# A change to a kernel

A Trainium2 kernel in Tile for eight cores. Each change is traced through the code before it is run; then its result is given, and at the end why.

## The inputs

From the reference program:

~~~python
kernel_name = 'mk_prb_d1_jaxref_r4_cb0548'
~~~

The reference program's inputs, by name, type and shape, before any split over the cores:

~~~text
L0_attn_hidden_states: bfloat16 [2, 4096, 256]
L0_attn_W_in: bfloat16 [256, 1288]
L0_attn_conv_w: bfloat16 [768, 4]
L0_attn_conv_b: bfloat16 [768]
L0_attn_dt_bias: bfloat16 [8]
L0_attn_A_log: bfloat16 [8]
L0_attn_D: bfloat16 [8]
L0_attn_rms_w: bfloat16 [512]
L0_attn_W_out: bfloat16 [512, 256]
L0_attn_ln_g: bfloat16 [256]
L0_attn_ln_b: bfloat16 [256]
L0_ffn_weight: bfloat16 [256, 256]
L0_ffn_aux_weight1: bfloat16 [256, 256]
L0_ffn_aux_weight2: bfloat16 [256, 256]
L0_ffn_bias: bfloat16 [256]
~~~

## The kernel

This version passes the check below.

~~~python
import numpy as np
import concourse.bass as bass
from concourse import mybir
from concourse.replica_groups import get_cc_xor_peer_info
F32 = mybir.dt.float32
BF16 = mybir.dt.bfloat16
ACT = mybir.ActivationFunctionType
ALU = mybir.AluOpType
ET = mybir.EngineType
PSUM = bass.MemoryType.PSUM
P = 128
NC = 8
T = P * NC
DM = 256
NH = 8
EPS = 1e-5
def input_shard_spec():
    return {}
def bc(ap, axis, n):
    return ap.unsqueeze(axis).to_broadcast(
        list(ap.shape[:axis]) + [n] + list(ap.shape[axis:])
    )
def heads(ap):
    return ap.rearrange("p (t q two) -> p t q two", t=4, two=2)
def per_head(ap):
    return ap.rearrange("p (t two) -> p t two", two=2).unsqueeze(2).to_broadcast([ap.shape[0], 4, 64, 2])
def kernel(tc, ins, outs):
    nc = tc.nc
    out = outs[0]
    pfx = "L0_attn_"
    hs = ins[pfx + "hidden_states"][:, :, :].rearrange("b t d -> (b t) d")
    w_in = ins[pfx + "W_in"]
    mask_tab = nc.inline_tensor(
        np.array([0, 1, 1, 1, 0, 1, 1, 1], dtype=np.float32).reshape(8, 1), name="halo_mask"
    )
    ecs_dram = nc.dram_tensor("ecs_dram", [64, P], BF16)
    import contextlib
    with contextlib.ExitStack() as st:
        cp = st.enter_context(tc.sbuf_pool(name="cp", bufs=1))
        wk = st.enter_context(tc.sbuf_pool(name="wk", bufs=2))
        ps_big = st.enter_context(tc.psum_pool(name="ps_big", bufs=3))
        ps_st = st.enter_context(tc.psum_pool(name="ps_st", bufs=2))
        ps_sm = st.enter_context(tc.psum_pool(name="ps_sm", bufs=2))
        ps_ms = st.enter_context(tc.psum_pool(name="ps_ms", bufs=1))
        srecv = cp.tile([P, 3, 528], BF16, name="srecv")
        recv = cp.tile([P, 7, NC, DM], BF16, name="recv")
        nc.vector.memset(srecv[:], 0.0)
        cc = st.enter_context(
            tc.collective(
                replica_groups=[list(range(8))],
                shared_outs=[srecv[:], recv[:]],
                sems=1 + NC,
            )
        )
        pid = nc.sync.partition_id()
        x_sb = cp.tile([P, NC + 1, DM], BF16, name="x_sb")
        xv = hs[bass.ds(pid * T, T), :].rearrange("(c p) d -> p c d", p=P)
        nc.sync.dma_start(out=x_sb[:, 0:4, :], in_=xv[:, 0:4, :])
        nc.sync.dma_start(out=x_sb[:, 4:8, :], in_=xv[:, 4:8, :])
        hp_ = nc.sync.snap((pid * T + (2 * 4096 - 3)) % (2 * 4096))
        nc.sync.dma_start(out=x_sb[0:3, NC, :], in_=hs[bass.ds(hp_, 3), :])
        hmask = cp.tile([P, 1], F32, name="hmask")
        nc.sync.dma_start(out=hmask[0:3, :], in_=mask_tab[bass.ds(pid, 1), :].to_broadcast([3, 1]))
        convw = cp.tile([P, 6, 2, 4], BF16, name="convw")
        cwv = ins[pfx + "conv_w"][:, :].rearrange("(t b c) k -> c t b k", b=2, c=64)
        w_sb = cp.tile([P, 2, 1288], BF16, name="w_sb")
        wv = w_in[:, :].rearrange("(k p) n -> p k n", p=P)
        for sh in range(2):
            nc.scalar.dma_start(out=convw[64 * sh:64 * sh + 64], in_=cwv)
        nc.scalar.dma_start(out=w_sb[:, :, 512:1288], in_=wv[:, :, 512:1288])
        alog = cp.tile([P, NH], BF16, name="alog")
        nc.scalar.dma_start(out=alog[:], in_=ins[pfx + "A_log"][:].unsqueeze(0).to_broadcast([P, NH]))
        dtb = cp.tile([P, NH], BF16, name="dtb")
        nc.scalar.dma_start(out=dtb[:], in_=ins[pfx + "dt_bias"][:].unsqueeze(0).to_broadcast([P, NH]))
        convb = cp.tile([P, 2], BF16, name="convb")
        nc.scalar.dma_start(out=convb[:], in_=ins[pfx + "conv_b"][512:768].rearrange("(t p) -> p t", p=P))
        cbx = cp.tile([P, 512], BF16, name="cbx")
        nc.vector.memset(cbx[:], 0.0)
        nc.sync.dma_start(out=cbx[0:1, :], in_=ins[pfx + "conv_b"][0:512].unsqueeze(0))
        dsb = cp.tile([P, NH], BF16, name="dsb")
        nc.sync.dma_start(out=dsb[:], in_=ins[pfx + "D"][:].unsqueeze(0).to_broadcast([P, NH]))
        nc.sync.dma_start(out=w_sb[:, :, 0:512], in_=wv[:, :, 0:512])
        ffw = cp.tile([P, 3, 2, DM], BF16, name="ffw")
        for i, nm in enumerate(["L0_ffn_weight", "L0_ffn_aux_weight1", "L0_ffn_aux_weight2"]):
            nc.sync.dma_start(out=ffw[:, i], in_=ins[nm][:, :].rearrange("(k p) n -> p k n", p=P))
        wo_sb = cp.tile([P, 4, DM], BF16, name="wo_sb")
        nc.sync.dma_start(out=wo_sb[:], in_=ins[pfx + "W_out"][:, :].rearrange("(k p) n -> p k n", p=P))
        rmsw = cp.tile([P, 4], BF16, name="rmsw")
        nc.sync.dma_start(out=rmsw[:], in_=ins[pfx + "rms_w"][:].rearrange("(t p) -> p t", p=P))
        g_bc = cp.tile([P, DM], BF16, name="g_bc")
        nc.sync.dma_start(out=g_bc[:], in_=ins[pfx + "ln_g"][:].unsqueeze(0).to_broadcast([P, DM]))
        b_bc = cp.tile([P, DM], BF16, name="b_bc")
        nc.sync.dma_start(out=b_bc[:], in_=ins[pfx + "ln_b"][:].unsqueeze(0).to_broadcast([P, DM]))
        fbias = cp.tile([P, DM], BF16, name="fbias")
        nc.vector.memset(fbias[:], 0.0)
        nc.sync.dma_start(out=fbias[0:1, :], in_=ins["L0_ffn_bias"][:].unsqueeze(0))
        ones = cp.tile([P, P], BF16, name="ones")
        nc.vector.memset(ones[:], 1.0)
        ident = cp.tile([P, P], BF16, name="ident")
        nc.gpsimd.affine_select(out=ident[:], in_=ones[:], pattern=[[-1, P]], compare_op=ALU.is_equal,
                                fill=0.0, base=0, channel_multiplier=1)
        triu = cp.tile([P, P], BF16, name="triu")
        nc.gpsimd.affine_select(out=triu[:], in_=ones[:], pattern=[[1, P]], compare_op=ALU.is_ge,
                                fill=0.0, base=0, channel_multiplier=-1)
        slow = cp.tile([P, P], BF16, name="slow")
        nc.gpsimd.affine_select(out=slow[:], in_=ones[:], pattern=[[-1, P]], compare_op=ALU.is_gt,
                                fill=0.0, base=0, channel_multiplier=1)
        e0 = cp.tile([P, P], BF16, name="e0")
        nc.gpsimd.affine_select(out=e0[:], in_=ones[:], pattern=[[0, P]], compare_op=ALU.is_equal,
                                fill=0.0, base=0, channel_multiplier=1)
        inv512 = cp.tile([P, 1], BF16, name="inv512")
        nc.vector.memset(inv512[:], 1.0 / 512.0)
        epsc = cp.tile([P, 1], F32, name="epsc")
        nc.vector.memset(epsc[:], EPS)
        dident = cp.tile([P, NH, P], BF16, name="dident")
        warm = ps_ms.tile([P, 512], F32, name="warm", tag="ms")
        wrhs = cp.tile([P, 512], BF16, name="wrhs")
        nc.vector.memset(wrhs[:], 0.0)
        for i in range(16):
            nc.tensor.matmul(warm[:], lhsT=ones[:], rhs=wrhs[:], start=True, stop=True)
        nc.scalar.preload_act_table_set("natural_log_exp_and_others")
        st.enter_context(tc.manual_schedule(engines={ET.Activation, ET.DVE, ET.PE}))
        st6 = cp.tile([P, NC + 1, 6], F32, name="st6")
        mv = cp.tile([P, NC + 1, 2], F32, name="mv")
        rstd = cp.tile([P, NC + 1], F32, name="rstd")
        nbias = cp.tile([P, NC + 1], F32, name="nbias")
        xn = cp.tile([P, NC + 1, DM], BF16, name="xn")
        xnT = cp.tile([P, 2, T], BF16, name="xnT")
        xnTh = cp.tile([P, 2, 4], BF16, name="xnTh")
        slot = [0, 1, 2, 3, 5, 6, 7, 8, 4]
        def rows(c):
            return slice(0, 3) if c == NC else slice(0, P)
        def ln_norm(eng, c):
            i, r = slot[c], rows(c)
            if eng is nc.scalar:
                eng.activation(xn[:, c, :], x_sb[:, c, :], ACT.Identity, bias=nbias[:, i:i + 1], scale=rstd[:, i:i + 1])
            else:
                eng.tensor_scalar(out=xn[r, c, :], in0=x_sb[r, c, :], scalar1=mv[r, i, 0:1],
                                  scalar2=rstd[r, i:i + 1], op0=ALU.subtract, op1=ALU.mult)
        def ln_bn(c):
            nc.vector.bn_stats(out=st6[rows(c), slot[c], :], in_=x_sb[rows(c), c, :])
        def ln_aggr(c):
            nc.vector.bn_aggr(out=mv[rows(c), slot[c], :], in_=st6[rows(c), slot[c], :])
        def ln_rstd(lo, hi):
            nc.scalar.activation(rstd[:, lo:hi], mv[:, lo:hi, 1], ACT.Ln, bias=epsc[:])
            nc.scalar.activation(rstd[:, lo:hi], rstd[:, lo:hi], ACT.Exp, scale=-0.5)
        def ln_nbias(lo):
            i = slot[lo]
            nc.vector.scalar_tensor_tensor(out=nbias[:, i + 3:i + 4], in0=mv[:, i + 3:i + 4, 0], scalar=-1.0,
                                           in1=rstd[:, i + 3:i + 4], op0=ALU.mult, op1=ALU.mult)
        def ln_apply(lo):
            ln_norm(nc.vector, lo)
            ln_norm(nc.scalar, lo + 3)
            ln_norm(nc.vector, lo + 1)
            ln_norm(nc.vector, lo + 2)
        def xn_transpose(hf):
            for k in range(2):
                pt = ps_sm.tile([P, 512], BF16, name="pt", tag="sm")
                for j in range(4):
                    nc.tensor.transpose(pt[:, j * P:(j + 1) * P], xn[:, hf * 4 + j, k * P:(k + 1) * P], ident[:])
                if k == 0:
                    nc.scalar.copy(xnT[:, k, hf * 512:(hf + 1) * 512], pt[:])
                else:
                    nc.vector.tensor_copy(xnT[:, k, hf * 512:(hf + 1) * 512], pt[:])
        def keep_warm(n):
            for _ in range(n):
                nc.tensor.matmul(warm[:], lhsT=ones[:], rhs=wrhs[:], start=True, stop=True)
        nc.vector.memset(mv[:, 4, :], 1.0)
        aexp = cp.tile([P, NH], F32, name="aexp")
        for c in range(4):
            ln_bn(c)
        for c in range(4):
            ln_aggr(c)
        ln_rstd(0, 4)
        ln_bn(4)
        ln_bn(5)
        ln_nbias(0)
        ln_apply(0)
        keep_warm(2)
        xn_transpose(0)
        keep_warm(2)
        cdiag = cp.tile([P, 6, 2, 2, 64], BF16, name="cdiag")
        order = [4, 0, 1, 2, 3]
        for ts in (slice(4, 6), slice(0, 2), slice(2, 4)):
            for sh in range(2):
                pr = slice(64 * sh, 64 * sh + 64)
                nc.gpsimd.affine_select(
                    out=cdiag[pr, ts].rearrange("p t b k c -> p (t b k) c"),
                    in_=convw[pr, ts].rearrange("p t b (k two) -> p (t b k) two", two=2)[:, :, sh:sh + 1].to_broadcast([64, 8, 64]),
                    pattern=[[0, 8], [-1, 64]], compare_op=ALU.is_equal, fill=0.0, base=0, channel_multiplier=1)
        pre = cp.tile([P, 6, T + 4], BF16, name="pre")
        act = cp.tile([P, 2, T], BF16, name="act")
        convbf = cp.tile([P, 2], F32, name="convbf")
        nc.vector.tensor_copy(convbf[:], convb[:])
        def pre_mm(hf, t, pool=None):
            pp = (pool or ps_big).tile([P, 512], F32, name="pp", tag="st" if pool else "big")
            for k in range(2):
                nc.tensor.matmul(pp[:], lhsT=w_sb[:, k, 512 + t * P:512 + (t + 1) * P],
                                 rhs=xnT[:, k, hf * 512:(hf + 1) * 512], start=(k == 0), stop=(k == 1))
            return pp
        def pre_evac(hf, t, eng, pp):
            dst = pre[:, t, 4 + hf * 512:4 + (hf + 1) * 512]
            if eng is nc.scalar:
                eng.copy(dst, pp[:])
            else:
                eng.tensor_copy(dst, pp[:])
        def pre_proj(hf, t, eng, pool=None):
            pre_evac(hf, t, eng, pre_mm(hf, t, pool))
        stk = cp.tile([P, 6, 2, T + 4], BF16, name="stk")
        def stack(ts, j0, j1, eng=nc.sync):
            for b in range(2):
                for sh in range(2):
                    eng.dma_start(out=stk[64 * sh:64 * sh + 64, ts, b, j0:j1],
                                  in_=pre[64 * b:64 * b + 64, ts, j0 + sh:j1 + sh])
        def conv(hf, t):
            pc = ps_big.tile([P, 512], F32, name="pc", tag="big")
            for p in range(2):
                for b in range(2):
                    nc.tensor.matmul(pc[64 * b:64 * b + 64, :], lhsT=cdiag[:, t, b, p, :],
                                     rhs=stk[:, t, b, 1 + 2 * p + hf * 512:1 + 2 * p + hf * 512 + 512],
                                     start=(p == 0), stop=(p == 1), skip_group_check=True)
            nc.scalar.activation(act[:, t - 4, hf * 512:(hf + 1) * 512], pc[:], ACT.Silu, bias=convbf[:, t - 4:t - 3])
        ecsb = cp.tile([P, NC, NH, P], BF16, name="ecsb")
        xtok = cp.tile([P, NC, 512], BF16, name="xtok")
        xdt = cp.tile([P, NC, 512], BF16, name="xdt")
        btok = cp.tile([P, NC, P], BF16, name="btok")
        sl = cp.tile([P, NC - 1, 512], BF16, name="sl")
        def b_tok(hf):
            pb = ps_sm.tile([P, 512], BF16, name="pb", tag="sm")
            for j in range(4):
                nc.tensor.transpose(pb[:, j * P:(j + 1) * P], act[:, 0, (hf * 4 + j) * P:(hf * 4 + j + 1) * P], ident[:])
            nc.scalar.copy(btok[:, hf * 4:hf * 4 + 4, :].rearrange("p c n -> p (c n)"), pb[:])
        def conv_x(c):
            px = ps_big.tile([P, 512], F32, name="px", tag="big")
            nc.tensor.matmul(px[:], lhsT=e0[:], rhs=cbx[:], start=True, stop=False, skip_group_check=True)
            for t in range(4):
                for b in range(2):
                    for p in range(2):
                        nc.tensor.matmul(px[:, t * P + 64 * b:t * P + 64 * b + 64],
                                         lhsT=stk[:, t, b, 1 + 2 * p + c * P:1 + 2 * p + (c + 1) * P],
                                         rhs=cdiag[:, t, b, p, :], start=False, stop=(p == 1), skip_group_check=True)
            nc.scalar.activation(xtok[:, c, :].rearrange("p (t q two) -> p t two q", t=4, two=2),
                                 px[:].rearrange("p (t two q) -> p t two q", t=4, two=2), ACT.Silu)
        xfs = {}
        def x_scale(c):
            xf = xfs[c] = wk.tile([P, 512], BF16, name="xf", bufs=4)
            nc.vector.tensor_tensor(out=heads(xf[:]), in0=heads(xtok[:, c, :]), in1=per_head(fdec[:, c, :]), op=ALU.mult)
            nc.gpsimd.tensor_tensor(out=heads(xdt[:, c, :]), in0=heads(xtok[:, c, :]), in1=per_head(dt[:, c, :]),
                                    op=ALU.mult)
        def state_chunk(c):
            xf = xfs.pop(c)
            pst = ps_st.tile([P, 512], F32, name="pst", tag="st")
            nc.tensor.matmul(pst[:], lhsT=btok[:, c, :], rhs=xf[:], start=True, stop=True)
            if c == 0:
                nc.scalar.copy(sl[:, 0, :], pst[:])
                return
            sn = sl[:, c, :] if c < NC - 1 else ssend[:, 0:512]
            sd = wk.tile([P, 512], BF16, name="sd")
            nc.vector.tensor_tensor(out=heads(sd[:]), in0=heads(sl[:, c - 1, :]), in1=per_head(dec[:, c, :]), op=ALU.mult)
            nc.vector.tensor_tensor(out=sn, in0=sd[:], in1=pst[:], op=ALU.add)
        zs = cp.tile([P, 4, T], BF16, name="zs")
        def z_proj(hf, t):
            pz = ps_sm.tile([P, 512], F32, name="pz", tag="sm")
            for k in range(2):
                nc.tensor.matmul(pz[:], lhsT=w_sb[:, k, t * P:(t + 1) * P], rhs=xnT[:, k, hf * 512:(hf + 1) * 512],
                                 start=(k == 0), stop=(k == 1))
            nc.scalar.activation(zs[:, t, hf * 512:(hf + 1) * 512], pz[:], ACT.Silu)
        fT = cp.tile([P, 2, DM], BF16, name="fT")
        uT = cp.tile([P, 2, DM], BF16, name="uT")
        fw = cp.tile([P, 2, DM], BF16, name="fw")
        def ffn_w(step):
            if step == 0:
                ptw = ps_sm.tile([P, 2, DM], BF16, name="ptw", tag="sm")
                for i in range(2):
                    for j in range(2):
                        nc.tensor.transpose(ptw[:, j, i * P:(i + 1) * P], ffw[:, 0, i, j * P:(j + 1) * P], ident[:])
                nc.scalar.copy(fT[:], ptw[:])
            elif step == 1:
                pu = ps_sm.tile([P, 2, DM], F32, name="pu", tag="sm")
                for e in range(2):
                    for k in range(2):
                        nc.tensor.matmul(pu[:, e, :], lhsT=ffw[:, 1, k, e * P:(e + 1) * P], rhs=fT[:, k, :],
                                         start=(k == 0), stop=(k == 1))
                nc.scalar.copy(uT[:], pu[:])
            else:
                pu2 = ps_sm.tile([P, 2, DM], F32, name="pu2", tag="sm")
                for i in range(2):
                    for k in range(2):
                        nc.tensor.matmul(pu2[:, i, :], lhsT=uT[:, k, i * P:(i + 1) * P], rhs=ffw[:, 2, k, :],
                                         start=(k == 0), stop=(k == 1))
                nc.scalar.copy(fw[:], pu2[:])
        tsum = cp.tile([P, NC, DM], BF16, name="tsum")
        def ffn(c):
            pf = ps_sm.tile([P, 2, DM], F32, name="pf", tag="sm")
            for j in range(2):
                nc.tensor.matmul(pf[:, j, :], lhsT=e0[:], rhs=fbias[:], start=True, stop=False)
                for k in range(2):
                    nc.tensor.matmul(pf[:, j, :], lhsT=xnT[:, k, (c + j) * P:(c + j + 1) * P], rhs=fw[:, k, :],
                                     start=False, stop=(k == 1))
            th = wk.tile([P, 2, DM], BF16, name="th", bufs=4)
            nc.scalar.activation(th[:], pf[:], ACT.Tanh)
            nc.gpsimd.tensor_tensor(out=tsum[:, c:c + 2], in0=tsum[:, c:c + 2], in1=th[:], op=ALU.add)
        gm = cp.tile([P, NC, P], BF16, name="gm")
        cdec = ecsb
        def g_half(hf):
            pg = ps_sm.tile([P, 4, P], F32, name="pg", tag="sm")
            for j in range(4):
                c = hf * 4 + j
                nc.tensor.matmul(pg[:, j, :], lhsT=act[:, 0, c * P:(c + 1) * P], rhs=act[:, 1, c * P:(c + 1) * P],
                                 start=True, stop=True)
            nc.vector.tensor_tensor(out=gm[:, hf * 4:hf * 4 + 4, :], in0=pg[:], in1=bc(triu[:], 1, 4), op=ALU.mult)
        def c_decay(c, eng=nc.vector):
            eng.tensor_tensor(out=cdec[:, c], in0=ecsb[:, c], in1=bc(act[:, 1, c * P:(c + 1) * P], 1, NH),
                                    op=ALU.mult)
        rmsf = cp.tile([P, 4], F32, name="rmsf")
        woc = cp.tile([P, 4, DM], BF16, name="woc")
        wst = cp.tile([P, 4, 6], F32, name="wst")
        wmv = cp.tile([P, 4, 2], F32, name="wmv")
        def wstats():
            nc.vector.tensor_copy(rmsf[:], rmsw[:])
            for t in range(4):
                nc.vector.bn_stats(out=wst[:, t, :], in_=wo_sb[:, t, :])
            for t in range(4):
                nc.vector.bn_aggr(out=wmv[:, t, :], in_=wst[:, t, :])
            for t in range(4):
                nc.vector.tensor_scalar(out=woc[:, t, :], in0=wo_sb[:, t, :], scalar1=wmv[:, t, 0:1],
                                        scalar2=rmsf[:, t:t + 1], op0=ALU.subtract, op1=ALU.mult)
        A, V = nc.scalar, nc.vector
        pre_proj(0, 0, A)
        ln_bn(NC)
        ln_aggr(NC)
        ln_rstd(4, 5)
        ln_bn(6)
        ln_bn(7)
        for c in (4, 5, 6, 7):
            ln_aggr(c)
        ln_rstd(5, 9)
        nc.vector.tensor_mul(rstd[0:3, 4:5], rstd[0:3, 4:5], hmask[0:3, :])
        ln_norm(nc.vector, NC)
        ln_nbias(4)
        ln_apply(4)
        pre_proj(0, 1, A)
        pre_proj(0, 2, V)
        p03 = pre_mm(0, 3, ps_st)
        p04 = pre_mm(0, 4, ps_st)
        pth = ps_sm.tile([P, 2, 4], BF16, name="pth", tag="sm")
        for k in range(2):
            nc.tensor.transpose(pth[:, k, 0:3], xn[0:3, NC, k * P:(k + 1) * P], ident[0:3, 0:3])
        nc.vector.tensor_copy(xnTh[:, :, 0:3], pth[:, :, 0:3])
        xn_transpose(1)
        php = ps_ms.tile([P, 6, 4], F32, name="php", tag="ms")
        for t in range(6):
            for k in range(2):
                nc.tensor.matmul(php[:, t, 0:3], lhsT=w_sb[:, k, 512 + t * P:512 + (t + 1) * P], rhs=xnTh[:, k, 0:3],
                                 start=(k == 0), stop=(k == 1))
        nc.vector.tensor_copy(pre[:, :, 1:4], php[:, :, 0:3])
        pre_evac(0, 3, V, p03)
        stack(slice(0, 4), 1, 515)
        pre_evac(0, 4, A, p04)
        dtp = ps_sm.tile([P, NC, NH], F32, name="dtp", tag="sm")
        for c in range(NC):
            for k in range(2):
                nc.tensor.matmul(dtp[:, c, :], lhsT=xnT[:, k, c * P:(c + 1) * P], rhs=w_sb[:, k, 1280:1288],
                                 start=(k == 0), stop=(k == 1))
        nc.scalar.activation(aexp[:], alog[:], ACT.Exp)
        ffn_w(0)
        dtr = cp.tile([P, NC, NH], F32, name="dtr")
        nc.vector.tensor_tensor(out=dtr[:], in0=dtp[:], in1=bc(dtb[:], 1, NC), op=ALU.add)
        dta = cp.tile([P, NC * NH], F32, name="dta")
        dtf = dtr[:].rearrange("p c h -> p (c h)")
        nc.vector.scalar_tensor_tensor(out=dta[:], in0=dtf, scalar=-1.0, in1=dtf, op0=ALU.mult, op1=ALU.min)
        nc.scalar.activation(dta[:], dta[:], ACT.Exp)
        nc.scalar.activation(dta[:], dta[:], ACT.Ln, bias=1.0)
        p14 = pre_mm(1, 4)
        p10 = pre_mm(1, 0)
        dt = cp.tile([P, NC, NH], BF16, name="dt")
        nc.vector.scalar_tensor_tensor(out=dta[:], in0=dtf, scalar=0.0, in1=dta[:], op0=ALU.max, op1=ALU.add)
        dA = cp.tile([P, NC, NH], BF16, name="dA")
        nc.vector.scalar_tensor_tensor(out=dA[:], in0=dta[:].rearrange("p (c h) -> p c h", h=NH), scalar=-1.0,
                                       in1=bc(aexp[:], 1, NC), op0=ALU.mult, op1=ALU.mult)
        dAf = dA[:].rearrange("p c h -> p (c h)")
        cums = ps_sm.tile([P, 5, 64], F32, name="cums", tag="sm")
        nc.tensor.matmul(cums[:, 0, :], lhsT=slow[:], rhs=dAf, start=True, stop=True)
        nc.tensor.matmul(cums[:, 1, :], lhsT=ones[:], rhs=dAf, start=True, stop=True)
        for c in range(NC):
            nc.tensor.matmul(cums[:, 2, c * NH:64], lhsT=ones[:], rhs=bc(dA[:, c, :], 1, NC - c), start=(c == 0),
                             stop=(c == NC - 1), skip_group_check=True)
        nc.tensor.matmul(cums[0:64, 3:5, :], lhsT=dAf, rhs=triu[:], start=True, stop=True)
        pre_evac(1, 4, V, p14)
        stack(4, 1, 1027)
        ffn_w(1)
        decs = cp.tile([P, 3, NC, NH], BF16, name="decs")
        nc.scalar.activation(decs[:].rearrange("p a c h -> p (a c h)"), cums[:, 0:3, :].rearrange("p a n -> p (a n)"),
                             ACT.Exp)
        dec, cumd = decs[:, 1], decs[:, 2]
        ecs = cp.tile([64, P], BF16, name="ecs")
        nc.scalar.activation(ecs[:], cums[0:64, 3:5, :].rearrange("p a n -> p (a n)"), ACT.Exp)
        etot = cp.tile([P, NH], F32, name="etot")
        nc.scalar.activation(etot[:], cums[:, 2, 56:64], ACT.Exp)
        nc.vector.tensor_copy(dt[:].rearrange("p c h -> p (c h)"), dta[:])
        fdec = cp.tile([P, NC, NH], BF16, name="fdec")
        nc.vector.tensor_tensor(out=fdec[:].rearrange("p c h -> p (c h)"), in0=decs[:, 0].rearrange("p c h -> p (c h)"),
                                in1=dta[:], op=ALU.mult)
        ssend = cp.tile([P, 528], BF16, name="ssend")
        nc.vector.tensor_copy(ssend[:, 512:528].bitcast(F32), etot[:])
        nc.gpsimd.affine_select(out=dident[:], in_=bc(dsb[:], 2, P), pattern=[[0, NH], [-1, P]],
                                compare_op=ALU.is_equal, fill=0.0, base=0, channel_multiplier=1)
        dAtri = cp.tile([P, NC, NH, P], BF16, name="dAtri")
        def tri(c):
            nc.gpsimd.affine_select(out=dAtri[:, c], in_=bc(dA[:, c, :], 2, P), pattern=[[0, NH], [1, P]],
                                    compare_op=ALU.is_ge, fill=0.0, base=0, channel_multiplier=-1)
        def seg_exp(c):
            for i in range(2):
                seg = ps_big.tile([P, 4, P], F32, name="seg", tag="big")
                nc.tensor.matmul(seg[:], lhsT=slow[:], rhs=dAtri[:, c, 4 * i:4 * i + 4, :], start=True, stop=True)
                nc.scalar.activation(dAtri[:, c, 4 * i:4 * i + 4, :], seg[:], ACT.Exp)
        def ecs_load(c):
            nc.sync.dma_start(out=ecsb[:, c:c + 4].rearrange("p c h l -> p (c h l)"),
                              in_=ecs_dram[c * NH:(c + 4) * NH, :].rearrange("a b -> (a b)").unsqueeze(0)
                              .to_broadcast([P, 4 * NH * P]))
        def tadd(c):
            nc.gpsimd.tensor_tensor(out=tsum[:, c], in0=x_sb[:, c, :], in1=b_bc[:], op=ALU.add)
        tri(0)
        tri(1)
        for c in range(NC):
            tadd(c)
        for c in range(2, NC):
            tri(c)
        nc.scalar.preload_act_table_set("silu_and_others")
        pre_evac(1, 0, V, p10)
        pre_proj(1, 1, V)
        nc.sync.dma_start(out=ecs_dram[:, :], in_=ecs[:])
        pre_proj(1, 2, A)
        pre_proj(1, 3, V)
        stack(slice(0, 4), 515, 1027)
        ffn_w(2)
        pre_proj(0, 5, V)
        pre_proj(1, 5, V)
        ecs_load(0)
        stack(5, 1, 1027)
        ecs_load(4)
        conv_x(0)
        z_proj(0, 0)
        conv_x(1)
        x_scale(0)
        z_proj(0, 1)
        wstats()
        conv_x(2)
        x_scale(1)
        conv(0, 4)
        conv_x(3)
        x_scale(2)
        conv(1, 4)
        b_tok(0)
        z_proj(0, 2)
        x_scale(3)
        state_chunk(0)
        z_proj(0, 3)
        state_chunk(1)
        b_tok(1)
        state_chunk(2)
        conv_x(4)
        x_scale(4)
        state_chunk(3)
        conv(0, 5)
        conv_x(5)
        x_scale(5)
        state_chunk(4)
        conv(1, 5)
        g_half(0)
        conv_x(6)
        x_scale(6)
        state_chunk(5)
        c_decay(0)
        ffn(0)
        conv_x(7)
        x_scale(7)
        state_chunk(6)
        c_decay(1)
        g_half(1)
        ffn(2)
        state_chunk(7)
        def decay_mul(c):
            nc.vector.tensor_tensor(out=dAtri[:, c], in0=dAtri[:, c], in1=bc(gm[:, c, :], 1, NH), op=ALU.mult)
        for arm in tc.SwitchCoreId([ET.Pool], n=128):
            rank = arm.logical % 8
            q = rank % 4
            for q2 in range(q + 1, 4):
                peer = get_cc_xor_peer_info(arm.logical, q ^ q2, node_id_4=arm.node_id_4)
                cc.remote_dma(srecv[:, q, :], ssend[:], remote_sem=cc.sems[0], pid=peer.peer_pid,
                              routing_id=peer.peer_routing_id, dma_engine_mask=peer.peer_dma_mask)
            inc = 0
            for q2 in range(q):
                peer_l = arm.logical ^ q ^ q2
                inc += bin(get_cc_xor_peer_info(peer_l, q ^ q2, node_id_4=arm.node_id_4).peer_dma_mask).count("1")
            if inc:
                cc.wait_inc(cc.sems[0], inc, acquire=[srecv[:]])
        for c in range(4):
            z_proj(1, c)
            c_decay(2 + c)
            if c in (1, 2):
                ffn(2 + 2 * c)
        for c in (6, 7):
            c_decay(c, nc.gpsimd)
        nc.scalar.preload_act_table_set("natural_log_exp_and_others")
        pos = {}
        po2 = [None]
        mss = {}
        hcs = {}
        obuf = cp.tile([P, NC, DM], BF16, name="obuf")
        sI = pre[:].rearrange("p t j -> p (t j)")[:, 0:NC * 512].rearrange("p (c j) -> p c j", c=NC)
        msum = ps_ms.tile([P, 512], F32, name="msum", tag="ms")
        r1 = cp.tile([P, NC], F32, name="r1")
        r2 = cp.tile([P, NC], F32, name="r2")
        ss2 = cp.tile([P, NC], F32, name="ss2")
        def init_state():
            drx = cp.tile([P, 3, NH], BF16, name="drx")
            nc.vector.tensor_copy(drx[:, 1:3], srecv[:, 1:3, 512:528].bitcast(F32))
            s0 = sI[:, 0, :]
            ta = wk.tile([P, 512], BF16, name="ta", bufs=1)
            nc.vector.tensor_tensor(out=heads(ta[:]), in0=heads(srecv[:, 0, 0:512]), in1=per_head(drx[:, 1]), op=ALU.mult)
            nc.vector.tensor_tensor(out=ta[:], in0=ta[:], in1=srecv[:, 1, 0:512], op=ALU.add)
            nc.vector.tensor_tensor(out=heads(ta[:]), in0=heads(ta[:]), in1=per_head(drx[:, 2]), op=ALU.mult)
            nc.vector.tensor_tensor(out=s0, in0=ta[:], in1=srecv[:, 2, 0:512], op=ALU.add)
            for c in range(3, NC):
                carry(nc.gpsimd, c)
        def carry(eng, c):
            eng.tensor_tensor(out=heads(sI[:, c, :]), in0=heads(sI[:, 0, :]), in1=per_head(cumd[:, c - 1]), op=ALU.mult)
            eng.tensor_tensor(out=sI[:, c, :], in0=sI[:, c, :], in1=sl[:, c - 1, :], op=ALU.add)
        pys, yqs = {}, {}
        def y_out(c, h):
            return pys[c][64 * (h % 2):64 * (h % 2) + 64, h // 2, :]
        def y_skip(c):
            pys[c] = ps_st.tile([P, 4, P], F32, name="py", tag="st")
            for h in range(NH):
                nc.tensor.matmul(y_out(c, h), lhsT=heads(xtok[:, c, :])[:, h // 2, :, h % 2], rhs=dident[:, h, :],
                                 start=(h < 2), stop=False, skip_group_check=True)
        def y_local(c):
            for h in range(NH):
                nc.tensor.matmul(y_out(c, h), lhsT=heads(xdt[:, c, :])[:, h // 2, :, h % 2], rhs=dAtri[:, c, h, :],
                                 start=False, stop=False, skip_group_check=True)
        def y_state(c):
            for h in range(NH):
                nc.tensor.matmul(y_out(c, h), lhsT=heads(sI[:, c, :])[:, h // 2, :, h % 2], rhs=cdec[:, c, h, :],
                                 start=False, stop=True, skip_group_check=True)
        def y_gate(c):
            y = wk.tile([P, 4, P], BF16, name="y")
            nc.vector.tensor_tensor(out=y[:], in0=pys.pop(c)[:], in1=zs[:, :, c * P:(c + 1) * P], op=ALU.mult)
            ysq = wk.tile([P, 4, P], BF16, name="ysq")
            nc.scalar.activation(ysq[:], y[:], ACT.Square)
            yqs[c] = y, ysq
        def out_proj(c):
            y, ysq = yqs.pop(c)
            if c >= 4:
                pt1 = ps_big.tile([P, 512], F32, name="po1", tag="big")
                po, ms = pt1[:, 0:DM], pt1[:, DM:DM + 1]
            else:
                if c % 2 == 0:
                    po2[0] = ps_sm.tile([P, 2, DM], F32, name="po", tag="sm")
                po, ms = po2[0][:, c % 2, :], msum[:, c:c + 1]
            pos[c], mss[c] = po, ms
            for t in range(4):
                nc.tensor.matmul(po, lhsT=y[:, t, :], rhs=woc[:, t, :], start=(t == 0), stop=(t == 3))
            for t in range(4):
                nc.tensor.matmul(ms, lhsT=ysq[:, t, :], rhs=inv512[:], start=(t == 0), stop=(t == 3))
        def norm_a(lo, hi):
            nc.scalar.activation(r1[:, lo:hi], msum[:, lo:hi] if lo < 4 else mss[lo], ACT.Ln, bias=epsc[:])
            nc.scalar.activation(r1[:, lo:hi], r1[:, lo:hi], ACT.Exp, scale=-0.5)
        def norm_h(lo, hi):
            for c in range(lo, hi):
                hcs[c] = wk.tile([P, DM], BF16, name="hc", bufs=4)
                nc.vector.scalar_tensor_tensor(out=hcs[c][:], in0=pos.pop(c), scalar=r1[:, c:c + 1],
                                               in1=xn[:, c, :], op0=ALU.mult, op1=ALU.add)
        def norm_b(lo, hi):
            for c in range(lo, hi):
                hsq = wk.tile([P, DM], BF16, name="hsq", bufs=1)
                nc.scalar.activation(hsq[:], hcs[c][:], ACT.Square, scale=1.0 / 16.0, accum_out=ss2[:, c:c + 1])
            nc.scalar.activation(r2[:, lo:hi], ss2[:, lo:hi], ACT.Ln, bias=epsc[:])
            nc.scalar.activation(r2[:, lo:hi], r2[:, lo:hi], ACT.Exp, scale=-0.5)
        def norm_c(lo, hi):
            for c in range(lo, hi):
                uu = wk.tile([P, DM], BF16, name="uu")
                nc.vector.scalar_tensor_tensor(out=uu[:], in0=hcs[c][:], scalar=r2[:, c:c + 1], in1=g_bc[:],
                                               op0=ALU.mult, op1=ALU.mult)
                nc.vector.tensor_tensor(out=obuf[:, c, :], in0=uu[:], in1=tsum[:, c, :], op=ALU.add)
        init_state()
        y_skip(0)
        seg_exp(0)
        y_skip(1)
        seg_exp(1)
        decay_mul(0)
        y_local(0)
        y_state(0)
        seg_exp(2)
        carry(nc.vector, 1)
        decay_mul(1)
        y_gate(0)
        carry(nc.vector, 2)
        decay_mul(2)
        for i in range(NC):
            if i + 3 < NC:
                seg_exp(i + 3)
            if i + 1 < NC:
                if i:
                    y_skip(i + 1)
                y_local(i + 1)
                y_state(i + 1)
            out_proj(i)
            if i in (2, 4):
                norm_b(i - 2, i)
            if i >= 4:
                norm_a(i, i + 1)
            if i + 1 < NC:
                y_gate(i + 1)
            if i in (3, 5):
                norm_c(i - 3, i - 1)
            if i + 3 < NC:
                decay_mul(i + 3)
            if i in (1, 3):
                norm_a(i - 1, i + 1)
                norm_h(i - 1, i + 1)
            if i >= 4:
                norm_h(i, i + 1)
                norm_b(i, i + 1)
            if i >= 5:
                norm_c(i - 1, i)
        norm_c(7, 8)
        ov = out[:, :, :].rearrange("b t d -> (b t) d").rearrange("(r c p) d -> p r c d", r=8, p=P)
        for arm in tc.SwitchCoreId([ET.Pool, ET.SP], n=128):
            rank = arm.logical % 8
            base = arm.logical - rank
            if rank:
                peer = get_cc_xor_peer_info(arm.logical, rank, node_id_4=arm.node_id_4)
                for c in range(NC):
                    cc.remote_dma(recv[:, rank - 1, c, :], obuf[:, c, :], remote_sem=cc.sems[1 + c], pid=peer.peer_pid,
                                  routing_id=peer.peer_routing_id, dma_engine_mask=peer.peer_dma_mask)
            else:
                inc = sum(
                    bin(get_cc_xor_peer_info(base + r, r, node_id_4=arm.node_id_4).peer_dma_mask).count("1")
                    for r in range(1, 8)
                )
                for c in range(NC):
                    nc.sync.dma_start(out=ov[:, 0, c, :], in_=obuf[:, c, :])
                    cc.wait_inc(cc.sems[1 + c], inc, acquire=[recv[:, :, c, :]])
                    nc.sync.dma_start(out=ov[:, 1:8, c, :], in_=recv[:, :, c, :])
~~~

## The check

Each version is built for the chip and then run in the instruction-level simulator with its race detector on. The run must end, and the outputs must be finite and agree with the reference within bounds. A version can fail by a data race, a semaphore race, a deadlock, NaN or inf, wrong values, a read of memory that it has not written, or a refusal by the build. The simulator fills memory that was never written with NaN and refuses most reads of bytes that still belong to an earlier tile. Tile gives a tile its slot at its first write; tiles of one tag take their slots in the order in which the code first writes them, while other ready work may be reordered; a deadlock over slots is found when the kernel is built.

## Change 1, to the kernel above

~~~diff
--- before.py
+++ after.py
@@ -172,10 +172,10 @@
         for c in range(4):
             ln_aggr(c)
         ln_rstd(0, 4)
+        ln_nbias(0)
+        ln_apply(0)
         ln_bn(4)
         ln_bn(5)
-        ln_nbias(0)
-        ln_apply(0)
         keep_warm(2)
         xn_transpose(0)
         keep_warm(2)
@@ -388,7 +388,7 @@
         nc.tensor.matmul(cums[0:64, 3:5, :], lhsT=dAf, rhs=triu[:], start=True, stop=True)
         pre_evac(1, 4, V, p14)
         stack(4, 1, 1027)
-        ffn_w(1)
+        pre_evac(1, 0, V, p10)
         decs = cp.tile([P, 3, NC, NH], BF16, name="decs")
         nc.scalar.activation(decs[:].rearrange("p a c h -> p (a c h)"), cums[:, 0:3, :].rearrange("p a n -> p (a n)"),
                              ACT.Exp)
@@ -427,23 +427,22 @@
         for c in range(2, NC):
             tri(c)
         nc.scalar.preload_act_table_set("silu_and_others")
-        pre_evac(1, 0, V, p10)
+        nc.sync.dma_start(out=ecs_dram[:, :], in_=ecs[:])
         pre_proj(1, 1, V)
-        nc.sync.dma_start(out=ecs_dram[:, :], in_=ecs[:])
         pre_proj(1, 2, A)
         pre_proj(1, 3, V)
         stack(slice(0, 4), 515, 1027)
-        ffn_w(2)
+        ffn_w(1)
         pre_proj(0, 5, V)
         pre_proj(1, 5, V)
+        stack(5, 1, 1027)
         ecs_load(0)
-        stack(5, 1, 1027)
         ecs_load(4)
         conv_x(0)
-        z_proj(0, 0)
+        ffn_w(2)
         conv_x(1)
         x_scale(0)
-        z_proj(0, 1)
+        z_proj(0, 0)
         wstats()
         conv_x(2)
         x_scale(1)
@@ -452,33 +451,33 @@
         x_scale(2)
         conv(1, 4)
         b_tok(0)
-        z_proj(0, 2)
+        z_proj(0, 1)
         x_scale(3)
         state_chunk(0)
-        z_proj(0, 3)
+        b_tok(1)
+        conv_x(4)
         state_chunk(1)
-        b_tok(1)
-        state_chunk(2)
-        conv_x(4)
         x_scale(4)
-        state_chunk(3)
         conv(0, 5)
         conv_x(5)
+        state_chunk(2)
         x_scale(5)
-        state_chunk(4)
         conv(1, 5)
         g_half(0)
+        state_chunk(3)
         conv_x(6)
+        state_chunk(4)
         x_scale(6)
+        c_decay(0)
+        z_proj(0, 2)
+        conv_x(7)
         state_chunk(5)
-        c_decay(0)
-        ffn(0)
-        conv_x(7)
         x_scale(7)
+        c_decay(1)
+        z_proj(0, 3)
         state_chunk(6)
-        c_decay(1)
         g_half(1)
-        ffn(2)
+        z_proj(1, 0)
         state_chunk(7)
         def decay_mul(c):
             nc.vector.tensor_tensor(out=dAtri[:, c], in0=dAtri[:, c], in1=bc(gm[:, c, :], 1, NH), op=ALU.mult)
@@ -495,14 +494,18 @@
                 inc += bin(get_cc_xor_peer_info(peer_l, q ^ q2, node_id_4=arm.node_id_4).peer_dma_mask).count("1")
             if inc:
                 cc.wait_inc(cc.sems[0], inc, acquire=[srecv[:]])
-        for c in range(4):
-            z_proj(1, c)
-            c_decay(2 + c)
-            if c in (1, 2):
-                ffn(2 + 2 * c)
+        c_decay(2)
+        ffn(0)
+        z_proj(1, 1)
+        c_decay(3)
+        z_proj(1, 2)
+        c_decay(4)
+        ffn(2)
+        z_proj(1, 3)
+        c_decay(5)
         for c in (6, 7):
             c_decay(c, nc.gpsimd)
-        nc.scalar.preload_act_table_set("natural_log_exp_and_others")
+        nc.scalar.preload_act_table_set("exp_and_others")
         pos = {}
         po2 = [None]
         mss = {}
@@ -538,11 +541,11 @@
         def y_local(c):
             for h in range(NH):
                 nc.tensor.matmul(y_out(c, h), lhsT=heads(xdt[:, c, :])[:, h // 2, :, h % 2], rhs=dAtri[:, c, h, :],
-                                 start=False, stop=False, skip_group_check=True)
+                                 start=False, stop=True, skip_group_check=True)
         def y_state(c):
             for h in range(NH):
                 nc.tensor.matmul(y_out(c, h), lhsT=heads(sI[:, c, :])[:, h // 2, :, h % 2], rhs=cdec[:, c, h, :],
-                                 start=False, stop=True, skip_group_check=True)
+                                 start=False, stop=False, skip_group_check=True)
         def y_gate(c):
             y = wk.tile([P, 4, P], BF16, name="y")
             nc.vector.tensor_tensor(out=y[:], in0=pys.pop(c)[:], in1=zs[:, :, c * P:(c + 1) * P], op=ALU.mult)
@@ -563,9 +566,11 @@
                 nc.tensor.matmul(po, lhsT=y[:, t, :], rhs=woc[:, t, :], start=(t == 0), stop=(t == 3))
             for t in range(4):
                 nc.tensor.matmul(ms, lhsT=ysq[:, t, :], rhs=inv512[:], start=(t == 0), stop=(t == 3))
+        def rsqrt(dst, src):
+            nc.gpsimd.tensor_scalar(out=dst, in0=src, scalar1=EPS, scalar2=-0.5, op0=ALU.add, op1=ALU.pow)
         def norm_a(lo, hi):
-            nc.scalar.activation(r1[:, lo:hi], msum[:, lo:hi] if lo < 4 else mss[lo], ACT.Ln, bias=epsc[:])
-            nc.scalar.activation(r1[:, lo:hi], r1[:, lo:hi], ACT.Exp, scale=-0.5)
+            nc.vector.tensor_copy(r1[:, lo:hi], msum[:, lo:hi] if lo < 4 else mss[lo])
+            rsqrt(r1[:, lo:hi], r1[:, lo:hi])
         def norm_h(lo, hi):
             for c in range(lo, hi):
                 hcs[c] = wk.tile([P, DM], BF16, name="hc", bufs=4)
@@ -575,8 +580,8 @@
             for c in range(lo, hi):
                 hsq = wk.tile([P, DM], BF16, name="hsq", bufs=1)
                 nc.scalar.activation(hsq[:], hcs[c][:], ACT.Square, scale=1.0 / 16.0, accum_out=ss2[:, c:c + 1])
-            nc.scalar.activation(r2[:, lo:hi], ss2[:, lo:hi], ACT.Ln, bias=epsc[:])
-            nc.scalar.activation(r2[:, lo:hi], r2[:, lo:hi], ACT.Exp, scale=-0.5)
+        def norm_r(lo, hi):
+            rsqrt(r2[:, lo:hi], ss2[:, lo:hi])
         def norm_c(lo, hi):
             for c in range(lo, hi):
                 uu = wk.tile([P, DM], BF16, name="uu")
@@ -584,46 +589,51 @@
                                                op0=ALU.mult, op1=ALU.mult)
                 nc.vector.tensor_tensor(out=obuf[:, c, :], in0=uu[:], in1=tsum[:, c, :], op=ALU.add)
         init_state()
+        seg_exp(0)
+        seg_exp(1)
         y_skip(0)
-        seg_exp(0)
         y_skip(1)
-        seg_exp(1)
+        y_state(0)
         decay_mul(0)
+        carry(nc.vector, 1)
+        ffn(4)
         y_local(0)
-        y_state(0)
-        seg_exp(2)
-        carry(nc.vector, 1)
+        y_state(1)
         decay_mul(1)
         y_gate(0)
+        seg_exp(2)
+        ffn(6)
+        y_local(1)
         carry(nc.vector, 2)
         decay_mul(2)
         for i in range(NC):
             if i + 3 < NC:
                 seg_exp(i + 3)
-            if i + 1 < NC:
-                if i:
-                    y_skip(i + 1)
+            if 0 < i < NC - 1:
+                y_skip(i + 1)
+                y_state(i + 1)
                 y_local(i + 1)
-                y_state(i + 1)
             out_proj(i)
             if i in (2, 4):
                 norm_b(i - 2, i)
-            if i >= 4:
-                norm_a(i, i + 1)
             if i + 1 < NC:
                 y_gate(i + 1)
-            if i in (3, 5):
-                norm_c(i - 3, i - 1)
+            if i in (2, 4):
+                norm_r(i - 2, i)
+                norm_c(i - 2, i)
             if i + 3 < NC:
                 decay_mul(i + 3)
             if i in (1, 3):
                 norm_a(i - 1, i + 1)
                 norm_h(i - 1, i + 1)
+            if i > 4:
+                norm_r(i - 1, i)
+                norm_c(i - 1, i)
             if i >= 4:
+                norm_a(i, i + 1)
                 norm_h(i, i + 1)
                 norm_b(i, i + 1)
-            if i >= 5:
-                norm_c(i - 1, i)
+        norm_r(7, 8)
         norm_c(7, 8)
         ov = out[:, :, :].rearrange("b t d -> (b t) d").rearrange("(r c p) d -> p r c d", r=8, p=P)
         for arm in tc.SwitchCoreId([ET.Pool, ET.SP], n=128):
~~~

### Trace

1. Hunks in order.
- LN: `ln_nbias(0)`/`ln_apply(0)` go ahead of `ln_bn(4)`, `ln_bn(5)`; touches `st6`, `mv`, `nbias`, `xn`.
- `pre_evac(1, 0, V, p10)` goes up to where `ffn_w(1)` stood; tag "big".
- The `ecs_dram` store goes up one place; `ffn_w(1)`, `ffn_w(2)` move later (tag "sm"); `stack(5, 1, 1027)` precedes `ecs_load(0)`.
- Middle phase: `z_proj`, `state_chunk`, `b_tok`, `conv_x`, `x_scale`, `c_decay`, `ffn` are re-interleaved; tags sm, st, big, xf.
- After the Pool switch: explicit order; `ffn(4)`, `ffn(6)` go to the tail; table set becomes `exp_and_others`.
- `stop` flags swap between `y_local` and `y_state`.
- `norm_a`: DVE copy of `msum`, then a GpSimd `rsqrt` with `ALU.pow`; the r2 half becomes `norm_r`.
- Tail loop: state before local; chunk 1 hoisted; `norm_*` reordered.

2. LN. Does `ln_apply(0)` read anything the moved lines make? It reads `mv` for slots 0..2, `rstd` for slots 0..3 and `nbias[:, 3:4]`. `ln_aggr(0..3)`, `ln_rstd(0, 4)` and `ln_nbias(0)` precede it. `ln_bn(4)`, `ln_bn(5)` fill `st6` slots 5 and 6, used by the later `ln_aggr`. Closed.

3. `p10`. Its matmul `p10 = pre_mm(1, 0)` is already issued before `dA`, so the DVE evacuation has a producer. `pre[:, 0, 516:1028]` is read by `stack(slice(0, 4), 515, 1027)`, still after all four half-1 evacuations. An earlier release only helps the three "big" slots.

4. FFN weights. `fT` comes from `ffn_w(0)`, then `ffn_w(1)` writes `uT`, `ffn_w(2)` writes `fw`; order 0, 1, 2 stands. The first user of `fw` is `ffn(0)`, after the switch. `ecs` is written by the ACT Exp before its store, and `ecs_load(0)` still follows that store in the code, so the DRAM dependence keeps its direction.

5. Does every call of the middle phase still happen, once? `z_proj(0, 0..3)`: after `conv_x(1)`, after `b_tok(0)`, before `conv_x(7)`, after `x_scale(7)`. `z_proj(1, 0)` precedes `state_chunk(7)`; 1, 2, 3 follow the switch. `c_decay` 0, 1, then 2..5 on DVE, 6 and 7 on GpSimd. `ffn` 0, 2, 4, 6. `conv_x`, `x_scale`, `state_chunk` 0..7. Complete.

6. Can the four `xf` slots deadlock the fixed-order engines? `x_scale(0..3)` take all four. `x_scale(4)` needs `state_chunk(0)`'s matmul: it is earlier, and needs `btok` 0 from `b_tok(0)`. `x_scale(5)` needs chunk 1, printed earlier; `x_scale(6)` needs chunk 2 and follows chunk 4; `x_scale(7)` needs chunk 3 and follows chunk 5. Every release lies earlier in code, so no cycle.

7. State order. `state_chunk(4)` reads `btok[:, 4]`; `b_tok(1)` now sits right after chunk 0, and its input `act[:, 0, 512:]` comes from `conv(1, 4)` before it. The two "st" slots: `pst` 2 reuses slot 0 after the ACT copy, `pst` 3 reuses slot 1 after the DVE add of chunk 1; both are issued earlier. `g_half(0)` follows `conv(0, 5)` and `conv(1, 5)`. `c_decay(0)` needs `act[:, 1]` and `ecsb`, both already issued.

8. Activation tables. After `exp_and_others`, ACT runs Exp, Tanh (`ffn(4)`, `ffn(6)`) and Square. Is any Silu or Ln left behind? The last Silu is `z_proj(1, 3)`, before the preload; both Ln uses of the tail are replaced. The Trainium skill's activation page lists exp and tanh in that set; it does not name square there, though it says the compiler places a load before an activation that needs one. A missing set would cost time at most.

9. PSUM accumulation of `py`. `y_skip` uses `start=(h < 2)`: h=0 clears quadrants 0 and 1 of the bank, h=1 quadrants 2 and 3; the other columns overwrite on clear bits. `y_state` then `y_local` add. Addition order does not matter, and the last group `y_local` now carries `stop=True`, ahead of `y_gate`. The PSUM page says the stop bit has no observable effect. `y_skip(0)`, `y_skip(1)` hold separate "st" slots, so neither `start` clears the other.

10. Tail prologue by hand.
PE: seg 0, seg 1, skip 0, skip 1, state 0, ffn 4, local 0, state 1, seg 2, ffn 6, local 1.
DVE: init, decay 0, carry 1, decay 1, gate 0, carry 2, decay 2.
ACT: Exp 0, Exp 1, Tanh 4, Square 0, Exp 2, Tanh 6.
Could PE wait on an ACT item stuck behind `y_gate(0)`? Square 0 waits on DVE gate 0, which waits on local 0; local 0 needs decay 0, which needs Exp 0. State 1 needs carry 1, ahead of gate 0 on DVE. Seg 2 needs "big" slots freed by Exp 0 and 1. `ffn(6)` needs an "sm" slot freed by an earlier ACT read. The chain always points back.

11. Loop. i=0: seg 3, `out_proj(0)`, gate 1 (local 1 was hoisted), decay 3. i=1: `y_skip(2)` takes chunk 0's slot, freed by gate 0; state 2 has `carry(nc.vector, 2)`; local 2 has decay 2; `out_proj(1)`; `norm_a(0, 2)`, `norm_h(0, 2)`. i=2: `norm_b(0, 2)`, gate 3, `norm_r(0, 2)`, `norm_c(0, 2)`. i=4: b, r and c for 2..3, then a, h, b for 4. i=5: r and c for 4, then a, h, b for 5. i=7: `0 < i < NC - 1` is false; r and c for 6, then a, h, b for 7. After the loop: r and c for 7. All eight `obuf` columns are written, and each `r2` is written before `norm_c` reads it.

12. Slots there. `hc` has 4: chunk 4 at i=4 reuses chunk 0's, released by `norm_c` at i=2; chunk 6 reuses chunk 2's, released at i=4; chunk 7 chunk 3's, likewise. `y`/`ysq` have 2: gate 2 at i=1 needs `out_proj(0)`, issued at i=0. `po` at c=2 takes the "sm" slot of `ffn(6)`, released by its Tanh. `po1` is read by `norm_a` and `norm_h`, both before later reuse of "big".

13. Is `rsqrt` legal and right? GpSimd cannot touch PSUM: `norm_a` first copies `msum` or `mss[lo]` on DVE into `r1`, SBUF fp32, and `norm_r` reads `ss2`, SBUF. The value is (x + EPS)^-0.5, the same as exp(-0.5 ln(x + eps)). The Trainium skill does not say whether GpSimd has `pow`; this is the open risk. The Pool work waits only on earlier DVE or ACT writes, and Tile makes the semaphores.

14. Bank conflict: DVE reads `msum[:, 0:2]` while PE may write `msum[:, 2:3]` in `out_proj(2)`. Tile serializes two engines on one bank within a tensor, and cleared bits leave finished columns' data intact.

15. Cross-core exchange: `ssend` still ends with `state_chunk(7)` before the switch, and no send of `ssend` needs the moved `ffn` work. `srecv` is read only after `wait_inc` with `acquire`.

16. Nothing found. The riskiest new access is the GpSimd `pow` between the DVE copy and `norm_h`; `nc.vector.tensor_copy(r1[:, lo:hi], ...)` closes its memory side, and only operator support stays unproven. A pass is forecast, with a build refusal as the remainder.

Verdict before the run: it passes the check (chance of passing: 86 in 100).

### Result

The version was refused by the build.

~~~text
AssertionError: tensor_scalar on nc.gpsimd: op0=add and op1=pow must each be one of bypass, add, subtract, mult, max, min, is_equal, is_gt, is_ge, is_le, is_lt, the Pool engine's TENSOR_SCALAR op set (neuron-cc: NCC_IXCG966 "Instruction engine check failed (Pool)"; a bit-vector op pair is a Vector-engine-only form there, NCC_IBIR766). not_equal and the bit-vector ops run on nc.vector.tensor_scalar; divide, pow, mod and abs_max on neither engine's tensor_scalar
~~~

## Trying a fix

The build rejects `op0=add` with `op1=pow` in the `tensor_scalar` on `nc.gpsimd`. Its list for Pool has no `pow`, and it adds that `pow` is on neither engine's `tensor_scalar`, so moving the line to `nc.vector` would not help. The change's helper `rsqrt` holds that line; `norm_a` and `norm_r` both reach it. Step 13 left this operator open. A repair has to supply (x + EPS)^-0.5 from supported operations: a ScalarE `Ln` with bias `epsc`, then `Exp` with scale -0.5. Mending the helper cures both callers and keeps the DVE copy, `norm_r` and the new order. `Ln` then follows `exp_and_others`, so the set holding exp and ln is preloaded before the tail loop, after the last Tanh of `ffn(6)`.

~~~diff
--- before.py
+++ after.py
@@ -568,5 +568,6 @@
                 nc.tensor.matmul(ms, lhsT=ysq[:, t, :], rhs=inv512[:], start=(t == 0), stop=(t == 3))
         def rsqrt(dst, src):
-            nc.gpsimd.tensor_scalar(out=dst, in0=src, scalar1=EPS, scalar2=-0.5, op0=ALU.add, op1=ALU.pow)
+            nc.scalar.activation(dst, src, ACT.Ln, bias=epsc[:])
+            nc.scalar.activation(dst, dst, ACT.Exp, scale=-0.5)
         def norm_a(lo, hi):
             nc.vector.tensor_copy(r1[:, lo:hi], msum[:, lo:hi] if lo < 4 else mss[lo])
@@ -607,4 +608,5 @@
         carry(nc.vector, 2)
         decay_mul(2)
+        nc.scalar.preload_act_table_set("natural_log_exp_and_others")
         for i in range(NC):
             if i + 3 < NC:
~~~

Both helper operations already pass in the kernel's earlier `ln_rstd`, so the refused `pow` is gone. The new risk is ScalarE's fixed order: each `Ln` waits for a DVE copy or a Square issued earlier, and `norm_h` or `norm_c` comes later on DVE, so no cycle appears. No tile is added. A second fault hidden by the early refusal, in the reordered slots or the extra preload, is the remaining risk; a pass is likely. Chance of passing: 88 in 100.

The patched version passed the check.

The run confirms that the listed operations build, and that the new order and the added preload pass the simulator's check; the patched version was not run on a chip. The patch cures the fault for the check. It gives up the move of the reciprocal square root to GpSimd: ScalarE again runs `Ln` and `Exp`. The copy of `msum` into `r1` could go too, since ScalarE reads PSUM. No run tested the extra preload alone.

## Why change 1 failed

The deciding rule is the builder's, given by the message: both ops of a `tensor_scalar` must belong to the set of the engine that runs it. Before change 1 the tail ran no `tensor_scalar` for this step. `norm_a` and `norm_b` used the ScalarE functions that `ln_rstd` uses, so the rule was never put to the test there.

On a chip. The build refuses this version, so no program exists and nothing reaches a chip.

The trace in hindsight. Step 13 went wrong. It asked "Is `rsqrt` legal and right?", settled the PSUM operand and the algebra, and left the operator as "the open risk". Step 16 then repeated that "only operator support stays unproven" and still forecast a pass, which the verdict put at 86 in 100. That forecast was false. Support for `ALU.pow` on GpSimd was in effect assumed.

The printed code gave a warning. Its GpSimd `tensor_tensor` calls use only `ALU.mult` and `ALU.add`, its other `tensor_scalar` calls use only `subtract` and `mult` on VectorE, and the rsqrt steps of the kernel before the change are built from ScalarE `Ln` and `Exp`. So `op1=ALU.pow` was a new op, in a `tensor_scalar` on an engine that runs no other `tensor_scalar` in the file. That does not prove a refusal; the builder's op list does.

The slot, loop and PSUM counts in steps 6 and 9 to 12 agree with the code on recount. The patched version keeps that order and passed, so the refusal hid no second fault that the check would find there.

To carry over. When a change moves arithmetic to another engine's `tensor_scalar`, check each of `op0` and `op1` against the op set the builder allows that engine, as well as the operands' memory. By this builder's message, `tensor_scalar` takes `pow` on neither GpSimd nor VectorE.
